# A change to a kernel

A Trainium2 kernel in raw Bass. Each change is traced through the code before it is run; then its result is given, and at the end why.

## The inputs

From the reference program:

~~~python
kernel_name = 'mk_adaln_d2_jaxref_r8_3ce3ea'
~~~

The reference program's inputs, by name, type and shape:

~~~text
L0_attn_x: float32 [16, 256, 128]
L0_attn_Wq: float32 [128, 128]
L0_attn_bq: float32 [128]
L0_attn_Wk: float32 [128, 128]
L0_attn_bk: float32 [128]
L0_attn_Wv: float32 [128, 128]
L0_attn_bv: float32 [128]
L0_attn_Wpos: float32 [128, 128]
L0_attn_Wout: float32 [128, 128]
L0_attn_bout: float32 [128]
L0_attn_u_bias: float32 [16, 8]
L0_attn_v_bias: float32 [16, 8]
L0_attn_ln_gamma: float32 [128]
L0_attn_ln_beta: float32 [128]
L0_ffn_router_w: float32 [8, 128]
L0_ffn_w_gate: float32 [8, 256, 128]
L0_ffn_w_up: float32 [8, 256, 128]
L0_ffn_w_down: float32 [8, 128, 256]
L0_c: float32 [16, 128]
L0_wmod: float32 [128, 768]
L1_attn_wq: float32 [128, 128]
L1_attn_bq: float32 [128]
L1_attn_wk: float32 [128, 128]
L1_attn_bk: float32 [128]
L1_attn_wv: float32 [128, 128]
L1_attn_bv: float32 [128]
L1_attn_wo: float32 [128, 128]
L1_attn_bo: float32 [128]
L1_ffn_w_gate: float32 [352, 128]
L1_ffn_w_up: float32 [352, 128]
L1_ffn_w_down: float32 [128, 352]
L1_c: float32 [16, 128]
L1_wmod: float32 [128, 768]
~~~

## The kernel

This version passes the check below. Parts that the changes do not touch are left out, as marked.

~~~python
import itertools
from contextlib import ExitStack
import numpy as np
import concourse.bass as bass
from concourse import mybir
F32 = mybir.dt.float32
F16 = mybir.dt.float16
I32 = mybir.dt.int32
ALU = mybir.AluOpType
ACT = mybir.ActivationFunctionType
AX_X = mybir.AxisListType.X
B, T, D = 16, 256, 128
H, DH = 16, 8
N = B * T
# ... lines 15 to 19 left out
NPOS = 2 * T - 1
ND = D + H
SCALE = float(DH) ** -0.5
C_POS, C_BD, C_ID, C_OWN, C_TOT = 0, 512, 640, 768, 784
WS = 64.0
VW = DH + 1
BANKS = (0, 4, 2, 6, 1, 5, 3, 7)
NAT_K, NAT_QV, NAT_QU = 0, 2, 4
FIRST = 3
# ... lines 29 to 45 left out
        self.eng, self.sem, self.n, self.base = eng, sem, 0, 0
# ... lines 47 to 52 left out
        self.eng, self.sem, self.n = eng, sem, 0
# ... lines 54 to 58 left out
def adaln_program(nc, a, out):
# ... lines 60 to 62 left out
    qv_d = nc.dram_tensor("queries_position", [H, 2, DH, N], F16, kind="Internal").ap()
    qu_d = nc.dram_tensor("queries_content", [H, 2, DH, N], F16, kind="Internal").ap()
    qvb_d = nc.dram_tensor("queries_position_batched", [128, N], F16, kind="Internal").ap()
# ... lines 66 to 71 left out
    def sem(name):
        return outer.enter_context(nc.semaphore(name))
    with outer:
        R1 = sb("R1", [128, N], F32, outer)
        R2 = sb("R2", [128, NT, D], F32, outer)
        CON = sb("CON", [128, C_TOT], F32, outer)
        MOD = [sb(f"MOD{l}", [128, 6, D], F32, outer) for l in range(2)]
        LNS = sb("LNS", [128, D], F32, outer)
        VEC3 = sb("VEC3", [128, 3], F32, outer)
# ... lines 81 to 83 left out
        XX = sb("XX", [128, 4 * N], F16, outer)
# ... lines 85 to 87 left out
        banks = [PS[:, i, :] for i in range(8)]
        XP, XC = ([XX[:, (2 * i + j) * N:(2 * i + j + 1) * N] for j in range(2)] for i in range(2))
        YP, YC = ([YY[:, (2 * i + j) * N // 2:(2 * i + j + 1) * N // 2] for j in range(2)] for i in range(2))
# ... lines 91 to 94 left out
        YPD, YCD = ([YY[:, 2 * N + T * (2 * i + j):2 * N + T * (2 * i + j + 1)] for j in range(2)] for i in range(2))
# ... lines 96 to 98 left out
        BY_BATCH = R1[:, :].rearrange("p (b i) -> p b i", b=B)
        NUM = R1[:, :].rearrange("p (b q s a) -> p q s a b", q=8, s=4, a=8)
        at = ExitStack()
        REG = sb("REG", [128, 12288], F32, at)
        COL = sb("COL", [128, 8], F32, at)
# ... lines 104 to 106 left out
        WQT, WKT, WPT, WVT, WOT = (sb(n, [128, 128], F32, at) for n in ("WQT", "WKT", "WPT", "WVT", "WOT"))
        NQB = sb("NQB", [128, N], F16, at)
        PT = sb("PT", [128, 2, 512], F16, at)
# ... lines 110 to 113 left out
        V = sb("V", [128, B * 2 * H * VW + 32], F32, at)
# ... lines 115 to 121 left out
        NAT = [REG[:, 2048 * j:2048 * j + 2048].bitcast(F16) for j in range(6)]
        OB = [REG[:, 11264 + 512 * j:11264 + 512 * j + 512] for j in range(2)]
        TMP = [REG[:, 10240 + 512 * j:10240 + 512 * j + 512] for j in range(2)]
        VB = V[:, 0:B * 2 * H * VW].rearrange("p (b j h e) -> p b j h e", b=B, j=2, e=VW)
# ... lines 126 to 179 left out
        ld_con, ld_pos, ld_w, ld_col = (sem(s) for s in ("ld_con", "ld_pos", "ld_w", "ld_col"))
# ... lines 181 to 184 left out
        khi_first, k_first, khi_out, k_out, qvb_out, qv_out, qu_out, pos_out, ones_set, w_low, hb_done, hi_done, x_high, f_round, l_tr, l_ev, root_done, centred, scale_done, mod_ready, bias_done, o_mul, l_mul = (sem(s) for s in ("khi_first", "k_first", "khi_out", "k_out", "qvb_out", "qv_out", "qu_out", "pos_out", "ones_set", "w_low", "hb_done", "hi_done", "x_high", "f_round", "l_tr", "l_ev", "root_done", "centred", "scale_done", "mod_ready", "bias_done", "o_mul", "l_mul"))
# ... lines 186 to 190 left out
        pe_prep, prep_done = sem("pe_prep"), sem("prep_done")
        h_ready, t_done, t_evac = sem("h_ready"), sem("t_done"), sem("t_evac")
        var_ready, rstd_ready = sem("var_ready"), sem("rstd_ready")
        proj, high_done, stage, v_mm, v_done = (sem(s) for s in ("proj", "high_done", "stage", "v_mm", "v_done"))
        zeroed = sem("zeroed")
        x_in = [sem(f"x_in{p}") for p in range(2)]
        y_in = [sem(f"y_in{p}") for p in range(2)]
        max_mm, max_done, neg_ready = (sem(s) for s in ("max_mm", "max_done", "neg_ready"))
# ... lines 199 to 213 left out
        f_ye, f_yg, x_round, f_xtr, f_wround = (sem(s) for s in ("f_ye", "f_yg", "x_round", "f_xtr", "f_wround"))
        stored = sem("stored")
        y_dense = [sem(f"y_dense{p}") for p in range(2)]
# ... lines 217 to 228 stand in the diff
            if kind == 1:
                return to.rearrange("p (i b) -> p i b", b=B), bank.rearrange("p (b i) -> p i b", b=B)
            return to, bank
        NORMS = ((1, 0), (1, 1), (1, 2), (2, 0), (1, 3), (2, 1), (2, 2), (2, 3))
        def turn(norm, q):
            return NORMS.index((norm, q)) + 1 if norm < 3 else 8 + 4 * (norm - 3) + q + 1
        FEATURES = [("q", c) for c in range(6)] + [("k", u) for u in range(8)] + [("q", 6), ("q", 7)] + [("k", u) for u in range(8, 16)]
# ... lines 236 to 242 stand in the diff
            return slice(b, b + 5, 4)
        def bursts(h):
            if h == 0:
                slots = [(k, 1, g) for g, k in enumerate((0, 1, 3, 4, 6, 7, 9, 10))]
# ... lines 247 to 254 stand in the diff
            for l in range(2):
                sp.dma_start(CTR[0:16, l, :], a[f"L{l}_c"]).then_inc(ld_c, 16)
            def quarter(q):
                for l in range(IL):
                    sp.dma_start(R2[B * l:B * (l + 1), 8 * q:8 * q + 8, :], x_tok[l][:, 8 * q:8 * q + 8]).then_inc(ld_x[q], 16)
# ... lines 260 to 264 left out
            for i, w in enumerate(("Wq", "Wk", "Wv", "Wpos", "Wout")):
                sp.dma_start(WN[:, i, :], a["L0_attn_" + w]).then_inc(ld_w, 16)
            quarter(3)
            for i, v in enumerate(("bq", "bk", "u_bias", "v_bias", "ln_gamma", "ln_beta")):
# ... lines 269 to 271 left out
                sp.dma_start(COL[:, i:i + 1], src).then_inc(ld_col, 16)
            sp.dma_start(CON[:, :C_BD], consts[:, :C_BD]).then_inc(ld_pos, 16)
            for dst, v in ((BVR, "bv"), (BOUT, "bout")):
                sp.dma_start(dst[:, :], a["L0_attn_" + v].partition_broadcast(128)).then_inc(ld_col, 16)
            def positions(h):
                p = h % 2
                src = pos_d[h]
                window = bass.AP(src.tensor, src.offset, [[64, 4], [512, 3 * DH], [1, 319]])
                sp.dma_start(TB[p][0:96, 0:319], window).then_inc(x_in[p], 16)
            def maximum_positions(h):
                p = h % 2
                src = pos_d[h, 0]
                window = bass.AP(src.tensor, src.offset, [[32, 8], [512, DH], [1, 287]])
                for half in range(2):
                    sp.dma_start(TM[p][64 * half:64 * half + 64, 0:287], window).then_inc(y_in[p], 16)
            def key_operands(h):
                sp.dma_start(KC[h % 2][0:96, :, :].rearrange("p c j -> p (c j)"),
                             k4_d[h].rearrange("w k d x -> (w k d) x")).then_inc(x_in[h % 2], 16)
# ... lines 290 to 298 stand in the diff
                        sp.dma_start(XP[p][to:to + 8, cols], NAT[NAT_QV + part][rows, cols]).then_inc(x_in[p], 16)
            def score_queries(h):
                p = h % 2
                both, high = qv_d[h].rearrange("k d x -> (k d) x"), qv_d[h, 0]
                for j in range(4):
                    cols = slice(1024 * (3 - j), 1024 * (3 - j) + 1024)
                    sp.dma_start(XP[p][24 * j:24 * j + 16, cols], both[:, cols]).then_inc(x_in[p], 16)
                    sp.dma_start(XP[p][24 * j + 16:24 * j + 24, cols], high[:, cols]).then_inc(x_in[p], 16)
                both, high = qu_d[h].rearrange("k d x -> (k d) x"), qu_d[h, 0]
                for w in range(4):
                    cols = slice(1024 * w, 1024 * w + 1024)
                    sp.dma_start(XC[p][24 * w:24 * w + 16, cols], both[:, cols]).then_inc(x_in[p], 16)
                    sp.dma_start(XC[p][24 * w + 16:24 * w + 24, cols], high[:, cols]).then_inc(x_in[p], 16)
            sp.wait_ge(prep_done, 4)
# ... lines 313 to 364 stand in the diff
                    key_operands(h + 1)
                    score_queries(h + 1)
            sp.wait_ge(max_mm, 8 * H)
# ... lines 368 to 372 left out
            for i, w in enumerate(("wq", "wk", "wv", "wo")):
# ... lines 374 to 379 left out
            sp.wait_ge(ev_done, H)
            sp.wait_ge(den_in, 16 * (H - 2))
            sp.dma_start(den_d[p].rearrange("(g x) -> g x", g=4), EV[p][DH:128:32, :]).then_inc(t_den_out, 16)
            sp.wait_ge(t_den_out, 16)
            sp.wait_ge(rec_out, 16 * (H - 2))
            sp.dma_start(RC[p][:, :], den_d[p].rearrange("(p x) -> p x", p=128)).then_inc(t_den_in, 16)
            sp.wait_ge(rec_ready, H)
            sp.wait_ge(rec_in, 64 * (H - 2))
            sp.dma_start(rec_d[p].rearrange("(p x) -> p x", p=128), RC[p][:, :]).then_inc(t_rec_out, 16)
            sp.wait_ge(t_rec_out, 16)
            sp.wait_ge(norm_done, H - 2)
# ... lines 391 to 394 left out
            for g in range(4):
                sp.dma_start(R1[DH * h:DH * h + DH, :].rearrange("p (c g x) -> p c g x", c=4, g=4)[:, :, g],
                             EV[p][32 * g:32 * g + DH, :].rearrange("p (c x) -> p c x", c=4)).then_inc(t_num_out, 16)
            sp.wait_ge(zeroed, 9)
# ... lines 399 to 405 left out
            for c in range(NT // 4 - 1):
                sp.wait_ge(f_out, 2 * c + 2)
                for l in range(IL):
                    sp.dma_start(out_tok[l][:, 4 * c:4 * c + 4, :],
                                 R2[B * l:B * (l + 1), 4 * c:4 * c + 4, :]).then_inc(stored, 16)
            sp.wait_ge(f_out, PAIRS)
            for l in range(IL):
                sp.dma_start(out_tok[l][:, NT - 4:NT - 1, :], R2[B * l:B * (l + 1), NT - 4:NT - 1, :]).then_inc(stored, 16)
            sp.wait_ge(f_out, U)
            for l in range(IL // 2):
                sp.dma_start(out_tok[l][:, NT - 1:, :], R2[B * l:B * (l + 1), NT - 1:, :]).then_inc(stored, 16)
            sp.wait_ge(stored, 16 * IL * (NT // 4) + 16 * IL // 2)
        @block.gpsimd
        def _(gp):
            gp.memset(LN[:, 5, :], -0.5).then_inc(zeroed, 1)
            gp.memset(LN[:, 6, :], float(np.exp(1.0))).then_inc(zeroed, 1)
            gp.wait_ge(zeroed, 2)
# ... lines 423 to 428 stand in the diff
                gp.tensor_tensor(LN[:, 2, tiles], LN[:, 1, tiles], LN[:, 5, tiles], ALU.pow).then_inc(root_done, 1)
                gp.wait_ge(root_done, turn(n, q))
                gp.tensor_tensor(LN[:, 3, tiles], LN[:, 0, tiles], LN[:, 2, tiles], ALU.mult).then_inc(rstd_ready, 1)
            def residual_bias(bias, gate, x, done):
                gp.tensor_tensor(bias, bias, gate, ALU.mult).then_inc(bias_done, 1)
                gp.wait_ge(bias_done, done)
                for c in range(8):
                    t = x[:, 4 * c:4 * c + 4, :]
                    last = gp.tensor_tensor(t, t, bias.unsqueeze(1).to_broadcast([128, 4, D]), ALU.add)
                last.then_inc(bias_done, 1)
                gp.wait_ge(bias_done, done + 1)
            def residual(products, x, tmp, done):
                for c in range(8):
                    gp.wait_ge(products, c + 1)
                    gp.tensor_tensor(R2[:, 4 * c:4 * c + 4, :], tmp[c % 2].rearrange("p (n d) -> p n d", n=4),
# ... lines 444 to 463 stand in the diff
            gp.wait_ge(h_ready, 8)
            gp.wait_ge(ld_col, 128)
            residual_bias(BOUT[:, :], MOD[0][:, 2, :], R2, 1)
            def sums_to_dram(h):
                gp.wait_ge(ev_done, h + 1)
                gp.dma_start(den_d[h % 2].rearrange("(g x) -> g x", g=4), EV[h % 2][DH:128:32, :]).then_inc(den_out, 16)
                gp.wait_ge(den_out, 16 * (h + 1))
                gp.dma_start(RC[h % 2][:, :], den_d[h % 2].rearrange("(p x) -> p x", p=128)).then_inc(den_in, 16)
            def normalise(h):
# ... lines 473 to 482 left out
                for g in range(4):
                    gp.dma_start(R1[DH * h:DH * h + DH, :].rearrange("p (c g x) -> p c g x", c=4, g=4)[:, :, g],
                                 EV[p][32 * g:32 * g + DH, :].rearrange("p (c x) -> p c x", c=4)).then_inc(num_out, 16)
# ... lines 486 to 488 left out
            gp.wait_ge(max_mm, 8 * H)
            gp.memset(FN, 0.0).then_inc(zeroed, 1)
            for q in range(4):
                for c in (2 * q, 2 * q + 1):
                    gp.wait_ge(o_mul, c + 1)
                    gp.tensor_tensor(R2[:, 4 * c:4 * c + 4, :], TMP[c % 2].rearrange("p (n d) -> p n d", n=4),
                                     R2[:, 4 * c:4 * c + 4, :], ALU.add).then_inc(o_add, 1)
# ... lines 496 to 507 left out
            def expert_residual(tc):
                gp.wait_ge(acc_free, tc + 1)
                x4 = R2[:, 4 * tc:4 * tc + 4, :]
                gp.tensor_tensor(x4, x4, ACC2[:, :, :], ALU.add).then_inc(moe_added, 1)
# ... lines 512 to 515 left out
            def low_hidden(tc, k):
                gp.wait_ge(hi_done, 16 * tc + k + 1)
                gp.tensor_tensor(HH[k % 4][:, 1, :], HB[k % 2][:, :], HH[k % 4][:, 0, :], ALU.subtract).then_inc(h_odd, 1)
# ... lines 519 to 543 left out
            def linear_residual(c):
                gp.wait_ge(l_mul, c + 1)
                gp.tensor_tensor(R2[:, 4 * c:4 * c + 4, :], EX[c % 2][:, :].rearrange("p (n d) -> p n d", n=4),
                                 R2[:, 4 * c:4 * c + 4, :], ALU.add).then_inc(l_od, 1)
# ... lines 548 to 561 left out
            def output(m):
# ... lines 563 to 568 left out
                gp.tensor_tensor(x, x, y, ALU.add).then_inc(f_out, 1)
# ... lines 570 to 586 left out
        def _(act):
            A = nc.scalar.activation
            act.wait_ge(pe_prep, 1)
            for l in range(2):
                A(CTR[:, l, 0:16], banks[l][:, 0:16], ACT.Silu).then_inc(act_s, 1)
            def centre_quarter(n, q, src, done):
                act.wait_ge(rstd_ready, turn(n, q))
                for t in range(8 * q, 8 * q + 8):
                    last = A(HN[:, t, :], src[:, t, :], ACT.Identity, bias=LN[:, 3, t:t + 1], scale=LN[:, 2, t:t + 1])
                    if t % 4 == 3:
                        last.then_inc(done, 1)
            def transposed_quarter(q):
                for c in (2 * q, 2 * q + 1):
                    act.wait_ge(t_done, c + 1)
                    A(BY_BATCH[:, :, 32 * c:32 * c + 32], banks[4 + c % 2].rearrange("p (i b) -> p b i", b=B), ACT.Identity,
                      bias=COL[:, 5:6], scale=COL[:, 4:5]).then_inc(t_evac, 1)
# ... lines 603 to 612 stand in the diff
                centre_quarter(1, q, R2, centred)
            centre_quarter(2, 0, HN, h_ready)
# ... lines 615 to 618 left out
            centre_quarter(2, 1, HN, h_ready)
            projected(0)
# ... lines 621 to 632 stand in the diff
                row = XC[n % 2][96:97, :].rearrange("p (r m c t a) -> p r c t m a", r=2, m=64, c=2, t=2)
                for r in range(2):
                    for c in range(2):
                        act.dma_start(row[:, r, c, half], NEG[half][64 * c:64 * c + 64, 8 * r:8 * r + 8]).then_inc(neg_in[half], 16)
            def first_content_queries(h):
                p, rows = h % 2, slice(DH * h, DH * h + DH)
                for w in range(4):
                    for k, part in enumerate(PARTS):
                        to = 24 * w + 8 * k
                        act.dma_start(XC[p][to:to + 8, 1024 * w:1024 * w + 1024],
                                      NAT[NAT_QU + part][rows, 1024 * w:1024 * w + 1024]).then_inc(x_in[p], 16)
            def widened(h, pieces):
                p = h % 2
                for piece in pieces:
                    j = piece % 8
                    if piece == 0:
                        act.wait_ge(y_dense[p], Y_DENSE * (h // 2 + 1))
                        act.wait_ge(max_mm, 8 * (h - 1))
                    if piece < 8:
                        to, queries = YP[p][:, :].rearrange("p (n s a) -> p s n a", n=8, s=8)[:, j], \
                            YPD[p].rearrange("p (n a) -> p n a", n=8)
                    else:
                        to, queries = YC[p][:, T * j:T * j + T], YCD[p]
                    last = A(to, queries, ACT.Copy, scale=CON[:, C_OWN + 8 - 8 * (piece // 8) + j:C_OWN + 9 - 8 * (piece // 8) + j])
                    if piece % 2:
                        last.then_inc(y_wide[p], 1)
            act.wait_ge(high_done, 24)
            act.dma_start(qu_d[0:FIRST, 0], NAT[NAT_QU][0:FIRST * DH, :]).then_inc(qu_first, 16)
            act.wait_ge(zeroed, 8)
            act.wait_ge(stage, 24)
# ... lines 663 to 665 left out
            for h in range(H):
                for u in range(8):
# ... lines 668 to 671 left out
                    elif u == 0:
                        act.wait_ge(khi_out, 16)
# ... lines 674 to 679 stand in the diff
                    if u in (3, 6) and h + 1 < H:
                        shift_row(h + 1, (u - 3) // 3)
            for c in range(12):
# ... lines 683 to 685 left out
                A(W2[w][:, 0, k4, :], t, ACT.Copy, scale=WS).then_inc(m_ev, 1)
            act.wait_ge(m_tr, 13)
            A(RT2[:, 0, :], banks[4][:, 0:E], ACT.Copy, scale=WS).then_inc(m_ev, 1)
            act.wait_ge(num_out, 64 * (H - 1))
            act.wait_ge(t_num_out, 64)
            for c in range(8):
                if c >= 2:
                    act.wait_ge(o_mm, c - 1)
                A(OB[c % 2].rearrange("p (q a b) -> p q a b", q=4, a=8), NUM[:, c % 2::2, c // 2], ACT.Copy).then_inc(o_in, 1)
# ... lines 695 to 700 left out
            def expert_input(c):
                act.wait_ge(t_done, 8 + c + 1)
                A(XH[:, 0, 512 * c:512 * c + 512], banks[6 + c % 2], ACT.Copy).then_inc(t_evac, 1)
            def linear_input(c):
                act.wait_ge(t_done, 16 + c + 1)
                A(BY_BATCH[:, :, 32 * c:32 * c + 32], banks[6 + c % 2].rearrange("p (i b) -> p b i", b=B), ACT.Copy)\
                    .then_inc(t_evac, 1)
            def feed_weights(part):
                act.wait_ge(f_tr, part + 1)
                if part == 0:
                    A(WGU, PS[:, 6:8, 0:FF], ACT.Copy).then_inc(f_ev, 1)
                else:
                    A(WD1[:, 0:2, :], banks[6][:, 0:256].rearrange("p (c d) -> p c d", c=2), ACT.Copy)
                    A(WD1[0:96, 2, :], banks[6][0:96, 256:384], ACT.Copy).then_inc(f_ev, 1)
            def high_hidden(tc, k):
                act.wait_ge(hb_done, 16 * tc + k + 3)
                act.wait_ge(y_mm, 8 * tc + k // 2 + 1)
                A(HH[k % 4][:, 0, :], HB[k % 2][:, :], ACT.Copy).then_inc(hi_done, 1)
# ... lines 719 to 740 left out
            for tc in range(8):
                for k in range(16):
                    act.wait_ge(gu_mm, 16 * tc + k + 1)
                    act.wait_ge(hb_done, 16 * tc + k + 1)
                    A(SG[k % 2][:, :], banks[k % 2][:, :], ACT.Silu, scale=1.0 / WS).then_inc(sg_done, 1)
# ... lines 746 to 750 left out
            def query_parts(c):
# ... lines 752 to 756 left out
                A(RL[n % 2][:, :], banks[c % 2], ACT.Relu, bias=BQ1).then_inc(l_ex, 1)
            def key_parts(u):
# ... lines 759 to 762 left out
                A(RL[n % 2][:, 0:256].rearrange("p (t d) -> p t d", t=2), k, ACT.Relu).then_inc(l_ex, 1)
# ... lines 764 to 782 left out
            def stationary(m):
# ... lines 784 to 787 left out
                A(XT[v][:, 0:n, :], banks[7][:, 0:128 * n].rearrange("p (u t) -> p u t", u=n), ACT.Copy).then_inc(f_xt, 1)
            def silu_gate(m):
                act.wait_ge(f_gu, m + 1)
                n = UNITS[m][1]
                A(SGP[:, 0:n, :], gate_up[:, 0:n, 0], ACT.Silu).then_inc(f_sg, 1)
            def evacuate_hidden(m):
# ... lines 794 to 800 left out
                A(HT[v][0:96, 0:n, 2, :], t[0:96, 0:n, 2], ACT.Copy).then_inc(f_hv, 1)
            def evacuate_output(m):
# ... lines 803 to 807 left out
                A(YB[v][:, 0:n, :], banks[6][:, 0:128 * n].rearrange("p (u d) -> p u d", u=n), ACT.Copy).then_inc(f_ye, 1)
# ... lines 809 to 826 left out
            for l in range(IL // 2, IL):
                act.dma_start(out_tok[l][:, NT - 1:, :], R2[B * l:B * (l + 1), NT - 1:, :]).then_inc(stored_last, 16)
            act.wait_ge(stored_last, 16 * IL // 2)
        @block.tensor
        def _(pe):
            mm, tr = nc.tensor.matmul, nc.tensor.transpose
# ... lines 833 to 836 left out
            last.then_inc(pe_prep, 1)
            pe.wait_ge(prep_done, 1)
            for l in range(2):
                pe.wait_ge(ld_mod[l], 16)
                mm(banks[2 * l], CTR[:, l, :], WMOD[l][:, 0:512], start=True, stop=True)
                mm(banks[2 * l + 1][:, 0:256], CTR[:, l, :], WMOD[l][:, 512:768], start=True, stop=True).then_inc(pe_prep, 1)
            pe.wait_ge(ld_w, 80)
            for i in range(4):
                last = tr(banks[6][:, 128 * i:128 * i + 128], WN[:, i, :], ident)
# ... lines 846 to 859 stand in the diff
                    BY_BATCH[:, batch_pair(chunk), :])[kind],
                   start=True, stop=True).then_inc(proj, 1)
            for q in range(4):
                transposes(2 * q)
                transposes(2 * q + 1)
                if q == 0:
                    pe.wait_ge(prep_done, 3)
                if q < 2:
# ... lines 868 to 889 stand in the diff
                    pe.wait_ge(y_in[p], Y_LOADS * (h // 2 + 1))
                    pe.wait_ge(y_wide[p], 8 * (h // 2 + 1))
                if h:
                    pe.wait_ge(max_done, n)
                elif g >= 2:
                    pe.wait_ge(max_done, g - 1)
                yp = YP[p][:, :].rearrange("p (m a) -> p a m", a=32)
                yc = YC[p][:, :].rearrange("p (m a) -> p a m", a=32)
                for i in range(2):
                    tiles = [(slice(64 * r, 64 * r + 64), 16 * c + 2 * g + i, banks[bank + r][64 * c:64 * c + 64, T * i:T * i + T])
                             for r in range(2) for c in range(2)]
                    for rows, a, o in tiles:
                        mm(o, yp[rows, a], TM[p][rows, 31 - a:31 - a + T], start=True, stop=False)
                    for rows, a, o in tiles:
                        last = mm(o, yc[rows, a], KM[p][rows, :], start=False, stop=True)
                last.then_inc(max_mm, 1)
            def scores(h, k):
                p, g = h % 2, 8 * h + k // 2
                jt, bank = k // 8, BANKS[k % 8]
# ... lines 909 to 914 stand in the diff
                    pe.wait_ge(exp_done, g - 1)
                o = ST[g % 2][:, k % 2, :]
                o_pos = o.rearrange("p (b s a) -> p a s b", s=4, a=8)
                xp = XP[p][:, :].rearrange("p (s a b) -> p a s b", s=4, b=B)
                for a in range(8):
                    y0 = 128 * jt - (8 * bank + a) + 63
                    mm(o_pos[:, a], TB[p][0:96, y0:y0 + 128], xp[0:96, 8 * bank + a], start=(a == 0), stop=False,
                       skip_group_check=True)
                xc = XC[p][:, :].rearrange("p (w c s k a) -> p c k w s a", w=4, c=4, s=4, k=8)
                for c in range(4):
                    last = mm(o[:, 128 * c:128 * c + 128].rearrange("p (b s a) -> p b s a", b=4, s=4),
                              KC[p][0:97, c, 128 * jt:128 * jt + 128], xc[0:97, c, bank],
# ... lines 927 to 929 left out
            def context_part(h, jt, half):
                if half == 0:
                    pe.wait_ge(exp_done, 8 * h + 4 * jt + 4)
# ... lines 933 to 939 stand in the diff
                    v0 = ((b * 2 + jt) * H + h) * VW
                    last = mm(PV[32 * g:32 * g + 32, c, :].rearrange("p (q x) -> p q x", q=8), V[:, v0:v0 + 32], p[:, b],
# ... lines 942 to 946 left out
            for h in range(H):
# ... lines 948 to 961 left out
            pe.wait_ge(max_done, 8 * H)
# ... lines 963 to 979 left out
            def expert_transposes(c):
# ... lines 981 to 985 left out
                last.then_inc(t_done, 1)
            def linear_transposes(c):
                pe.wait_ge(h_ready, 16 + c + 1)
# ... lines 989 to 995 stand in the diff
                    last = tr(banks[6 + c % 2][:, 128 * j:128 * j + 128], HN2[:, 4 * c + j, :], ident)
                last.then_inc(t_done, 1)
# ... lines 998 to 1004 stand in the diff
                            last = tr(banks[6 + w][:, 128 * c:128 * c + m], FN[0:m, 384 * w + 128 * c:384 * w + 128 * c + 128],
                                      ident[0:m, 0:m])
# ... lines 1007 to 1052 left out
            pe.sem_inc(y_mm, 2)
# ... lines 1054 to 1057 left out
            for tc in range(8):
                for k in range(16):
                    experts_up(tc, k)
                    if k % 2 == 0:
# ... lines 1062 to 1065 left out
                        elif tc:
                            expert_down(tc - 1, E - 2 + k // 2)
                    beside(tc, k)
            expert_down(7, E - 2)
            expert_down(7, E - 1)
# ... lines 1071 to 1077 stand in the diff
            def keys_values(u):
                if u >= 2:
                    pe.wait_ge(l_kvd, 2 * (u - 2) + 2)
                jt = u // 8
                for t in range(2):
                    last = mm(banks[2 + u % 2][:, 256 * t:256 * t + 256], BY_BATCH[:, 2 * (u % 8) + t, 128 * jt:128 * jt + 128],
# ... lines 1084 to 1196 left out
        def _(ve):
            TT, TS, STT = nc.vector.tensor_tensor, nc.vector.tensor_scalar, nc.vector.scalar_tensor_tensor
            step = Chain(ve, dve)
            ve.sem_inc(hb_done, 2)
# ... lines 1201 to 1215 left out
            def quarter_statistics(q, done, count):
# ... lines 1217 to 1240 left out
                STT(var, var, 1.0 / D, t, ALU.mult, ALU.add).then_inc(var_ready, 1)
                yield
            def quarter_modulated(order, q, dst, scale, shift, ready=h_ready):
# ... lines 1244 to 1248 left out
                for c in (2 * q, 2 * q + 1):
                    t = dst[:, 4 * c:4 * c + 4, :]
                    norm.wait()
                    TT(t, t, shift.unsqueeze(1).to_broadcast([128, 4, D]), ALU.add).then_inc(ready, 1)
                    yield
            def quantised(x, m, s, am, chain, done):
# ... lines 1255 to 1273 left out
                STT(m, s, 1.5 * 2 ** 22, m, ALU.max, ALU.subtract).then_inc(done, 1)
                yield
            def feed_weights():
                ve.wait_ge(ld_ff, 80)
                for part, (lo, nb) in enumerate(((0, 48), (768, FF // 16))):
                    w = FN[:, lo:lo + 16 * nb].rearrange("p (k s) -> p k s", s=16)
                    t = [b[:, 0:16 * nb].rearrange("p (k s) -> p k s", s=16) for b in (WS0, WS1)]
                    if part:
                        ve.wait_ge(f_w, part)
                    yield from quantised(w, t[0], t[1], [v[:, 0:nb] for v in WAM], norm, f_wround)
                    ve.wait_ge(f_wround, part + 1)
                    TT(w, t[0], WAM[2][:, 0:nb].unsqueeze(2).to_broadcast([128, nb, 16]), ALU.mult).then_inc(f_w, 1)
# ... lines 1286 to 1300 left out
            def modulation(l):
                ve.wait_ge(pe_prep, 2 + l)
# ... lines 1303 to 1307 left out
            def gates(l):
                for m in (2, 5):
                    gate, sign = MOD[l][:, m, :], LNS[:, :]
                    step(TS(sign, gate, 0.0, 2.0, ALU.is_ge, ALU.mult))
                    step(STT(gate, gate, -1.0, gate, ALU.mult, ALU.max))
                    step(TS(gate, gate, 0.25, None, ALU.max))
                    step(STT(gate, sign, -1.0, gate, ALU.add, ALU.mult))
# ... lines 1315 to 1320 left out
            last.then_inc(prep_done, 1)
# ... lines 1322 to 1333 left out
            step(TT(VEC3[:, 2:3], COL[:, 0:1], COL[:, 2:3], ALU.add))
            step(TS(VEC3[:, 1:3], VEC3[:, 1:3], SCALE, None, ALU.mult))
            nc.vector.tensor_copy(VEC3[:, 0:1], COL[:, 1:2]).then_inc(prep_done, 1)
            ve.wait_ge(pe_prep, 4)
            nc.vector.tensor_copy(WPT[:, :], banks[6][:, 384:512])
            TS(WQT[:, :], banks[6][:, 0:128], SCALE, None, ALU.mult)
            nc.vector.tensor_copy(WKT[:, :], banks[6][:, 128:256])
            nc.vector.tensor_copy(WVT[:, :], banks[6][:, 256:384])
            step(nc.vector.tensor_copy(WOT[:, :], banks[7][:, 0:128]))
            ve.sem_inc(prep_done, 1)
# ... lines 1344 to 1368 stand in the diff
                nc.vector.tensor_reduce(MX[h % 2][:, :].rearrange("p (r a) -> p r a", r=2)[:, :, 2 * g:2 * g + 2],
                                        PS[:, bank:bank + 2, :].rearrange("p r (i j) -> p r i j", i=2), AX_X, ALU.max)\
                    .then_inc(max_done, 1)
            def negate(h, half):
                ve.wait_ge(max_done, 8 * h + 4 * half + 4)
                if h:
                    ve.wait_ge(neg_in[half], 64 * h)
                TS(NEG[half][:, :].rearrange("p (r a) -> p r a", r=2),
                   MX[h % 2][:, :].rearrange("p (r a) -> p r a", r=2)[:, :, 8 * half:8 * half + 8],
                   -1.0, None, ALU.mult).then_inc(neg_ready, 1)
            def evacuate_context(h):
# ... lines 1380 to 1382 left out
                elif h == 0:
                    ve.wait_ge(qu_out, 32)
# ... lines 1385 to 1388 left out
            def widened(h, piece):
                p = h % 2
                if piece == 0:
                    ve.wait_ge(y_dense[p], Y_DENSE)
                j = 2 * (piece % 4)
                if piece < 4:
                    to = YP[p][:, :].rearrange("p (n s a) -> p s n a", n=8, s=8)[:, j:j + 2]
                    queries = YPD[p].rearrange("p (n a) -> p n a", n=8).unsqueeze(1).to_broadcast([128, 2, 8, 32])
                    own = OWN[:, 8 + j:10 + j].unsqueeze(2).unsqueeze(3).to_broadcast([128, 2, 8, 32])
                else:
                    to = YC[p][:, :].rearrange("p (n t) -> p n t", n=8)[:, j:j + 2]
                    queries = YCD[p].unsqueeze(1).to_broadcast([128, 2, T])
                    own = OWN[:, j:j + 2].unsqueeze(2).to_broadcast([128, 2, T])
                TT(to, queries, own, ALU.mult).then_inc(y_wide[p], 1)
            def burst(h, g):
# ... lines 1404 to 1416 stand in the diff
                    if h and k == 3:
                        evacuate_context(h - 1)
                    if h and k == 11:
                        inverse_sums(h - 1)
            def weights_low(chunks):
                for c in chunks:
# ... lines 1423 to 1425 left out
                    STT(W2[w][:, 1, k4, :], t, WS, W2[w][:, 0, k4, :], ALU.mult, ALU.subtract).then_inc(w_low, 1)
# ... lines 1427 to 1433 left out
            TT(EV[p_end], EV[p_end], RB[p_end], ALU.mult).then_inc(t_norm, 1)
            weights_low(range(8, 12))
            ve.wait_ge(m_ev, 13)
            STT(RT2[:, 1, :], banks[4][:, 0:E], WS, RT2[:, 0, :], ALU.mult, ALU.subtract).then_inc(w_low, 1)
            def gate_projection(c, bank, gate, tmp, product, added):
                if c >= 2:
                    ve.wait_ge(added, c - 1)
                TT(tmp.rearrange("p (n d) -> p n d", n=4), bank.rearrange("p (n d) -> p n d", n=4),
                   gate.unsqueeze(1).to_broadcast([128, 4, D]), ALU.mult).then_inc(product, 1)
            def attention_gate(c):
                ve.wait_ge(o_mm, c + 1)
# ... lines 1445 to 1451 stand in the diff
                tiles = slice(16 * half, 16 * half + 16)
                wide = [128, 16, E]
# ... lines 1454 to 1459 left out
                gate(TS(l0, lg[:, 0], 1.0 / WS, None, ALU.mult))
# ... lines 1461 to 1464 left out
                for onehot, best, place in ((l1, top, rank), (l3, gap, rank2)):
                    gate.wait()
                    if onehot is l1:
                        ve.sem_inc(lg_read, 1)
# ... lines 1469 to 1487 left out
                TT(gap, gap, top, ALU.subtract).then_inc(gap_ready, 1)
# ... lines 1489 to 1506 left out
                TS(combine, combine, 1.0 / WS, None, ALU.mult).then_inc(weights_ready, 1)
# ... lines 1508 to 1726 left out
~~~

## The check

Each version is built for the chip and then run in the instruction-level simulator with its race detector on. The run must end, and the outputs must be finite and agree with the reference within bounds. A version can fail by a data race, a semaphore race, a deadlock, NaN or inf, wrong values, a read of memory that it has not written, or a refusal by the build. The simulator fills memory that was never written with NaN and refuses most reads of bytes that still belong to an earlier tile.

## Change 1, to the kernel above

~~~diff
--- before.py
+++ after.py
@@ -217,12 +217,13 @@
         y_wide = [sem(f"y_wide{p}") for p in range(2)]
         qvb_first, qu_first = sem("qvb_first"), sem("qu_first")
         l_feat, stored_last = sem("l_feat"), sem("stored_last")
+        t_evac_dve, batched, content_first = sem("t_evac_dve"), sem("batched"), sem("content_first")
         block = outer.enter_context(nc.Block())
         x_tok = a["L0_attn_x"].rearrange("b (n l) d -> l b n d", l=IL)
         out_tok = out.rearrange("b (n l) d -> l b n d", l=IL)
         def projection(c):
-            kind, chunk = (1, c) if c < 4 else (0, c - 4) if c < 12 else (1, c - 8) if c < 16 else (2, c - 16)
-            return kind, chunk, banks[c % 6]
+            kind, chunk = (1, c) if c < 6 else (0, c - 6) if c < 14 else (1, c - 8) if c < 16 else (2, c - 16)
+            return kind, chunk, banks[c if c < 4 else (0, 1, 4, 5, 2, 3)[(c - 4) % 6]]
         def natural(c, part):
             kind, chunk, bank = projection(c)
             to = NAT[2 * kind + part][:, 512 * chunk:512 * chunk + 512]
@@ -236,7 +237,7 @@
         def feature(kind, n):
             return FEATURES.index((kind, n))
         PARTS = (0, 1, 0)
-        X_FIRST, X_LOADS = (16 * (12 + 12 + 2), 16 * (8 + 8 + 2)), 16 * (8 + 8 + 2)
+        X_FIRST, X_LOADS = (16 * (12 + 12 + 2), 16 * (12 + 2)), 16 * (8 + 8 + 2)
         Y_LOADS, Y_DENSE = 16 * 3, 16 * 2
         def batch_pair(chunk):
             b = 8 * (chunk % 2) + chunk // 2
@@ -247,8 +248,10 @@
             else:
                 slots = [(2 * g - 4, h + 1, g) for g in range(2, 8)]
             return [slot for slot in slots + [(12, h + 2, 0), (14, h + 2, 1)] if slot[1] < H]
+        def value_bank(c):
+            return banks[(6, 7, 4, 5, 6, 7, 0, 1)[c]]
         def maximum_banks(h, g):
-            return 6 if h == 0 and g % 2 else 4
+            return 2 if h == 0 and g % 2 else 4
         @block.sync
         def _(sp):
             sp.dma_start(CON[:, C_BD:], consts[:, C_BD:]).then_inc(ld_con, 16)
@@ -290,9 +293,9 @@
             def maximum_keys(h):
                 sp.dma_start(KM[h % 2][:, :], khi_d[DH * h:DH * h + DH, :].rearrange("d (n j) -> n d j", n=B))\
                     .then_inc(y_in[h % 2], 16)
-            def first_position_queries(h):
+            def first_position_queries(h, strips):
                 p, rows = h % 2, slice(DH * h, DH * h + DH)
-                for j in range(4):
+                for j in strips:
                     cols = slice(1024 * (3 - j), 1024 * (3 - j) + 1024)
                     for k, part in enumerate(PARTS):
                         to = 24 * j + 8 * k
@@ -313,52 +316,59 @@
             for k, part in enumerate((0, 0, 1)):
                 sp.dma_start(pos_d[:, k, :, 0:NPOS], PT[:, part, 0:NPOS]).then_inc(pos_out, 16)
             sp.wait_ge(pos_out, 48)
-            def maximum_stationaries(h):
+            def dense_position_queries(h):
                 sp.dma_start(YPD[h % 2], qvb_d[DH * h:DH * h + DH, :].rearrange("d (k x) -> k d x", x=T)).then_inc(y_dense[h % 2], 16)
+            def dense_content_queries(h):
                 sp.dma_start(YCD[h % 2], qu_d[h, 0].rearrange("d (n t) -> n d t", n=B)).then_inc(y_dense[h % 2], 16)
             first = slice(0, FIRST * DH)
             sp.wait_ge(zeroed, 8)
             for h in range(2):
                 positions(h)
                 maximum_positions(h)
-            sp.wait_ge(high_done, 12)
+            sp.wait_ge(high_done, 14)
             sp.dma_start(khi_d[first, :], NAT[NAT_K][first, :]).then_inc(khi_first, 16)
-            sp.wait_ge(high_done, 16)
-            sp.dma_start(qvb_d[first, :], NQB[first, :]).then_inc(qvb_first, 16)
-            sp.wait_ge(khi_first, 16)
-            maximum_keys(0)
-            sp.wait_ge(stage, 12)
+            sp.wait_ge(stage, 14)
             for h in range(2):
                 for k, part in enumerate((0, 0, 1)):
                     sp.dma_start(k4_d[h, :, k].rearrange("w d x -> d w x"),
                                  NAT[NAT_K + part][DH * h:DH * h + DH, :].rearrange("p (w x) -> p w x", w=4)).then_inc(k_first, 16)
-            sp.wait_ge(qvb_first, 16)
-            sp.wait_ge(qu_first, 16)
-            maximum_stationaries(0)
-            sp.wait_ge(stage, 16)
-            first_position_queries(0)
+            sp.wait_ge(batched, 8)
+            sp.dma_start(qvb_d[first, :], NQB[first, :]).then_inc(qvb_first, 16)
+            sp.wait_ge(khi_first, 16)
+            maximum_keys(0)
             sp.wait_ge(k_first, 16 * 6)
             key_operands(0)
+            sp.wait_ge(qvb_first, 16)
+            dense_position_queries(0)
+            sp.wait_ge(stage, 16)
+            first_position_queries(0, range(2))
+            sp.wait_ge(qu_first, 16)
+            dense_content_queries(0)
+            first_position_queries(0, range(2, 4))
             maximum_keys(1)
-            maximum_stationaries(1)
+            dense_position_queries(1)
+            dense_content_queries(1)
             key_operands(1)
+            sp.wait_ge(y_wide[0], 8)
+            dense_position_queries(2)
+            dense_content_queries(2)
+            first_position_queries(1, range(4))
             sp.wait_ge(max_mm, 8)
             maximum_positions(2)
             maximum_keys(2)
-            maximum_stationaries(2)
-            sp.wait_ge(qv_out, 32)
-            sp.wait_ge(qu_out, 32)
-            score_queries(1)
             for h in range(1, H):
                 if h == 1:
                     sp.wait_ge(khi_out, 16)
                     sp.wait_ge(k_out, 16 * 12)
                     sp.wait_ge(qvb_out, 16)
+                    sp.wait_ge(qv_out, 32)
+                    sp.wait_ge(qu_out, 32)
                 if h + 2 < H:
                     sp.wait_ge(max_mm, 8 * h + 8)
                     maximum_positions(h + 2)
                     maximum_keys(h + 2)
-                    maximum_stationaries(h + 2)
+                    dense_position_queries(h + 2)
+                    dense_content_queries(h + 2)
                 if h + 1 < H:
                     sp.wait_ge(st_mm, 8 * h)
                     positions(h + 1)
@@ -423,6 +433,8 @@
             for t in KC:
                 gp.memset(t[96:97, :, :], 1.0).then_inc(zeroed, 1)
             gp.wait_ge(zeroed, 4)
+            for t in (*XP, *XC):
+                gp.memset(t[:, :].bitcast(F32), 0.0).then_inc(zeroed, 1)
             def quarter_root(n, q):
                 tiles = slice(8 * q, 8 * q + 8)
                 gp.wait_ge(var_ready, turn(n, q))
@@ -444,20 +456,33 @@
                                      x[:, 4 * c:4 * c + 4, :], ALU.add).then_inc(done, 1)
             for n, q in NORMS:
                 quarter_root(n, q)
-            for t in (*XP, *XC):
-                gp.memset(t[:, :].bitcast(F32), 0.0).then_inc(zeroed, 1)
             gp.memset(V[:, :], 1.0).then_inc(ones_set, 1)
+            def batched_queries(c):
+                chunk = projection(c)[1]
+                gp.wait_ge(high_done, c + 1)
+                for r in range(2):
+                    last = gp.tensor_copy(
+                        NQB[:, 2048 * r + 256 * (7 - chunk):2048 * r + 256 * (8 - chunk)].rearrange("p (w c i) -> p w c i", w=2, c=4),
+                        NAT[NAT_QV][:, 512 * chunk:512 * chunk + 512].rearrange("p (i c w) -> p w c i", c=4, w=4)[:, 2 * r:2 * r + 2])
+                last.then_inc(batched, 1)
+            for c in (*range(6), 14, 15):
+                batched_queries(c)
             rest = slice(FIRST * DH, 128)
-            gp.wait_ge(high_done, 12)
+            gp.wait_ge(khi_first, 16)
+            gp.wait_ge(k_first, 16 * 6)
             gp.dma_start(khi_d[rest, :], NAT[NAT_K][rest, :]).then_inc(khi_out, 16)
-            gp.wait_ge(stage, 12)
             for k, part in enumerate((0, 0, 1)):
                 for w in range(4):
                     gp.dma_start(k4_d[2:H, w, k], NAT[NAT_K + part][2 * DH:128, 1024 * w:1024 * w + 1024]).then_inc(k_out, 16)
-            gp.wait_ge(stage, 24)
+            gp.wait_ge(x_in[0], X_FIRST[0])
             for part in range(2):
-                gp.dma_start(qv_d[1:H, part], NAT[NAT_QV + part][DH:128, :]).then_inc(qv_out, 16)
-            for part, h in ((0, FIRST), (1, 1)):
+                gp.dma_start(qv_d[2:H, part], NAT[NAT_QV + part][2 * DH:128, :]).then_inc(qv_out, 16)
+            for w in range(4):
+                for k, part in enumerate(PARTS):
+                    to = 24 * w + 8 * k
+                    gp.dma_start(XC[1][to:to + 8, 1024 * w:1024 * w + 1024],
+                                 NAT[NAT_QU + part][DH:2 * DH, 1024 * w:1024 * w + 1024]).then_inc(content_first, 16)
+            for part, h in ((0, FIRST), (1, 2)):
                 gp.dma_start(qu_d[h:H, part], NAT[NAT_QU + part][DH * h:128, :]).then_inc(qu_out, 16)
             gp.dma_start(qvb_d[rest, :], NQB[rest, :]).then_inc(qvb_out, 16)
             gp.wait_ge(mod_ready, 1)
@@ -603,10 +628,6 @@
             def projected(c):
                 kind, chunk, bank = projection(c)
                 act.wait_ge(proj, c + 1)
-                if kind == 1:
-                    for r in range(2):
-                        A(NQB[:, 2048 * r + 256 * (7 - chunk):2048 * r + 256 * (8 - chunk)].rearrange("p (w c i) -> p w c i", w=2, c=4),
-                          bank.rearrange("p (c w i) -> p w c i", c=4, w=4)[:, 2 * r:2 * r + 2], ACT.Identity, bias=VEC3[:, 1:2])
                 A(*natural(c, 0), ACT.Identity, bias=VEC3[:, kind:kind + 1]).then_inc(high_done, 1)
             for q in range(3):
                 act.wait_ge(ld_x[q], 128)
@@ -621,12 +642,8 @@
             projected(1)
             transposed_quarter(1)
             centre_quarter(2, 2, HN, h_ready)
-            projected(2)
-            projected(3)
-            transposed_quarter(2)
             centre_quarter(2, 3, HN, h_ready)
-            transposed_quarter(3)
-            for c in range(4, 24):
+            for c in range(2, 24):
                 projected(c)
             def shift_row(n, half):
                 act.wait_ge(neg_ready, 2 * n + half + 1)
@@ -674,6 +691,7 @@
                         act.wait_ge(k_out, 16 * 12)
                     elif u == 4:
                         act.wait_ge(qv_out, 32)
+                        act.wait_ge(x_in[1], X_FIRST[1])
                     A(P[jt][:, 1024 * up:1024 * up + 1024].rearrange("p (k x) -> p k x", k=2), ST[u % 2], ACT.Exp).then_inc(exp_done, 1)
                     if u < 5 and h + 2 < H:
                         widened(h + 2, range((0, 4, 7, 10, 13)[u], (4, 7, 10, 13, 16)[u]))
@@ -846,14 +864,18 @@
             tr(banks[7][:, 0:128], WN[:, 4, :], ident).then_inc(pe_prep, 1)
             def transposes(c):
                 pe.wait_ge(h_ready, c + 1)
-                if c >= 2:
+                if c >= 6:
+                    pe.wait_ge(t_evac_dve, c - 5)
+                elif c >= 2:
                     pe.wait_ge(t_evac, c - 1)
                 for j in range(4):
                     last = tr(banks[4 + c % 2][:, 128 * j:128 * j + 128], HN[:, 4 * c + j, :], ident)
                 last.then_inc(t_done, 1)
             def project(c):
                 kind, chunk, bank = projection(c)
-                if c >= 6:
+                if c in (4, 5):
+                    pe.wait_ge(stage, c - 3)
+                elif c >= 8:
                     pe.wait_ge(stage, c - 5)
                 mm(bank, (WKT, WQT, WQT)[kind][:, :],
                    (BY_BATCH[:, batch_pair(chunk), :], BY_BATCH[:, :, 32 * chunk:32 * chunk + 32],
@@ -868,22 +890,29 @@
                     pe.wait_ge(t_evac, 2 * q + 2)
                     project(2 * q)
                     project(2 * q + 1)
-            pe.wait_ge(ld_pos, 16)
-            mm(banks[7][:, 0:NPOS], WPT[:, :], CON[:, C_POS:C_POS + NPOS], start=True, stop=True).then_inc(pe_prep, 1)
-            pe.wait_ge(t_evac, 8)
-            for c in range(4, 24):
+                if q == 1:
+                    pe.wait_ge(ld_pos, 16)
+                    mm(banks[7][:, 0:NPOS], WPT[:, :], CON[:, C_POS:C_POS + NPOS], start=True, stop=True).then_inc(pe_prep, 1)
+            for c in (4, 5):
+                pe.wait_ge(t_evac_dve, c - 3)
+                project(c)
+            pe.wait_ge(t_evac_dve, 4)
+            for c in range(6, 24):
                 project(c)
             pe.wait_ge(prep_done, 4)
             for c in range(8):
-                if c >= 2:
-                    pe.wait_ge(v_done, c - 1)
+                if c in (2, 3):
+                    pe.wait_ge(stage, 20)
+                elif c in (4, 5):
+                    pe.wait_ge(v_done, c - 3)
+                elif c >= 6:
+                    pe.wait_ge(stage, 24)
                 for j in range(4):
                     b, jt = 2 * c + j // 2, j % 2
-                    last = mm(banks[6 + c % 2][:, 128 * j:128 * j + 128],
+                    last = mm(value_bank(c)[:, 128 * j:128 * j + 128],
                               BY_BATCH[:, b, 128 * jt:128 * jt + 128], WVT[:, :], start=True, stop=True)
                 last.then_inc(v_mm, 1)
-            pe.wait_ge(stage, 24)
-            pe.wait_ge(v_done, 8)
+            pe.wait_ge(v_done, 4)
             def maximum_scores(h, g):
                 p, n, bank = h % 2, 8 * h + g, maximum_banks(h, g)
                 if g == 0:
@@ -909,6 +938,12 @@
                 if k == 0:
                     pe.wait_ge(x_in[p], X_FIRST[p] + X_LOADS * (h // 2))
                     pe.wait_ge(neg_in[0], 64 * (h + 1))
+                    if h == 0:
+                        pe.wait_ge(v_done, 6)
+                    elif h == 1:
+                        pe.wait_ge(content_first, 16 * 12)
+                elif h == 0 and k == 2:
+                    pe.wait_ge(max_done, 8)
                 elif k == 4:
                     pe.wait_ge(neg_in[1], 64 * (h + 1))
                 if k % 2 == 0 and g >= 2:
@@ -933,7 +968,7 @@
                     if jt == 0 and h:
                         pe.wait_ge(ev_done, h)
                     elif jt == 0:
-                        pe.wait_ge(max_done, 8)
+                        pe.wait_ge(v_done, 8)
                 p = P[jt].rearrange("p (q b x) -> p b q x", q=8, b=B)
                 for b in range(8 * half, 8 * half + 8):
                     c, g = b // 4, b % 4
@@ -989,7 +1024,7 @@
                 if c == 0:
                     pe.wait_ge(lg_read, 2)
                 elif c >= 2:
-                    pe.wait_ge(t_evac, 16 + c - 1)
+                    pe.wait_ge(t_evac, 12 + c - 1)
                 if c == 2:
                     pe.wait_ge(f_ev, 2)
                 for j in range(4):
@@ -998,7 +1033,7 @@
             def feed_transposes(part):
                 pe.wait_ge(f_w, part + 1)
                 if part == 0:
-                    pe.wait_ge(t_evac, 16 + 2)
+                    pe.wait_ge(t_evac, 12 + 2)
                     for w in range(2):
                         for c in range(3):
                             m = (128, 128, 96)[c]
@@ -1071,7 +1106,7 @@
             pe.wait_ge(ld_l1, 128)
             q_bi = QT[:, :].rearrange("p (b i) -> p b i", b=B)
             def queries(c):
-                pe.wait_ge(t_evac, 16 + c + 1)
+                pe.wait_ge(t_evac, 12 + c + 1)
                 if c >= 2:
                     pe.wait_ge(l_ex, feature("q", c - 2) + 1)
                 mm(banks[c % 2], L1W[:, 0, :], BY_BATCH[:, :, 32 * c:32 * c + 32], start=True, stop=True).then_inc(l_q, 1)
@@ -1344,25 +1379,33 @@
             for q in (2, 3):
                 modulated(q)
                 statistics(HN, slice(8 * q, 8 * q + 8))
-            ve.wait_ge(pe_prep, 5)
-            step(nc.vector.tensor_copy(PT[:, 0, 0:NPOS], banks[7][:, 0:NPOS]))
-            step(TT(PT[:, 1, 0:NPOS], banks[7][:, 0:NPOS], PT[:, 0, 0:NPOS], ALU.subtract))
-            ve.sem_inc(prep_done, 1)
-            for c in range(24):
+            def transposed(c):
+                ve.wait_ge(t_done, c + 1)
+                TS(BY_BATCH[:, :, 32 * c:32 * c + 32], banks[4 + c % 2].rearrange("p (i b) -> p b i", b=B),
+                   COL[:, 4:5], COL[:, 5:6], ALU.mult, ALU.add).then_inc(t_evac_dve, 1)
+            def low_parts(c):
                 kind, chunk, bank = projection(c)
                 low, product = natural(c, 1)
                 ve.wait_ge(high_done, c + 1)
                 STT(low, product, VEC3[:, kind:kind + 1], natural(c, 0)[0],
                     ALU.add, ALU.subtract).then_inc(stage, 1)
-            for l in range(2):
-                gates(l)
-            ve.sem_inc(mod_ready, 1)
-            ve.wait_ge(ones_set, 1)
-            for c in range(8):
+            def values(c):
                 ve.wait_ge(v_mm, c + 1)
-                TT(VB[:, 2 * c:2 * c + 2, :, :, 0:DH], banks[6 + c % 2].rearrange("p (b j h e) -> p b j h e", b=2, j=2, e=DH),
+                TT(VB[:, 2 * c:2 * c + 2, :, :, 0:DH], value_bank(c).rearrange("p (b j h e) -> p b j h e", b=2, j=2, e=DH),
                    BVR[:, :].rearrange("p (h e) -> p h e", e=DH).unsqueeze(1).unsqueeze(1).to_broadcast([128, 2, 2, H, DH]),
                    ALU.add).then_inc(v_done, 1)
+            low_parts(0)
+            low_parts(1)
+            transposed(4)
+            transposed(5)
+            ve.wait_ge(pe_prep, 5)
+            step(nc.vector.tensor_copy(PT[:, 0, 0:NPOS], banks[7][:, 0:NPOS]))
+            step(TT(PT[:, 1, 0:NPOS], banks[7][:, 0:NPOS], PT[:, 0, 0:NPOS], ALU.subtract))
+            ve.sem_inc(prep_done, 1)
+            transposed(6)
+            transposed(7)
+            for c in range(2, 24):
+                low_parts(c)
             def maximum(h, g):
                 bank = maximum_banks(h, g)
                 ve.wait_ge(max_mm, 8 * h + g + 1)
@@ -1404,13 +1447,31 @@
                 maximum(h, g)
                 if g % 4 == 3:
                     negate(h, g // 4)
-            for piece in range(8):
+            ve.wait_ge(ones_set, 1)
+            values(0)
+            values(1)
+            widened(0, 0)
+            widened(0, 1)
+            values(2)
+            values(3)
+            for piece in range(2, 8):
                 widened(0, piece)
             for g in range(8):
                 burst(0, g)
-                widened(1, g)
+                if g == 3:
+                    values(6)
+                    values(7)
+            values(4)
+            values(5)
+            for piece in range(8):
+                widened(1, piece)
             for h in range(H):
                 for k in range(16):
+                    if h == 0 and k == 2:
+                        gates(0)
+                        ve.sem_inc(mod_ready, 1)
+                    elif h == 1 and k == 11:
+                        gates(1)
                     for follows, head, g in bursts(h):
                         if follows == k:
                             burst(head, g)
@@ -1445,7 +1506,7 @@
                 gate_projection(c, banks[2 + c % 2], MOD[0][:, 2, :], TMP[c % 2], o_mul, o_add)
             def expert_low(c):
                 cols = slice(512 * c, 512 * c + 512)
-                ve.wait_ge(t_evac, 8 + c + 1)
+                ve.wait_ge(t_evac, 4 + c + 1)
                 TT(XH[:, 1, cols], banks[6 + c % 2], XH[:, 0, cols], ALU.subtract).then_inc(x_high, 1)
             gate = Later(ve, gate_dve)
             def gating(half):
~~~

### Trace

1. Inventory, in diff order.
- New semaphores `t_evac_dve`, `batched`, `content_first`. `projection` reorders c (6 of kind 1, 8 of kind 0, 2 of kind 1, 8 of kind 2) and its banks.
- `X_FIRST[1]` drops to 16*(12+2). `value_bank` is added; `maximum_banks` gives 2 instead of 6 for odd g of head 0.
- SP: the first loads are reordered, `score_queries(1)` is replaced by `first_position_queries(1, range(4))`, and waits move.
- Pool: the XP/XC memsets move up, `batched_queries` writes NQB, and XC[1] loads count on `content_first`.
- ACT: the NQB writes go, transposed quarters 2 and 3 go, and `x_in[1]` is awaited at u == 4.
- PE: new waits for transposes, projections, values and scores. DVE: `transposed`, `low_parts`, `values`, moved `gates`. Later `t_evac` counts drop by 4.

2. Projection banks. c = 0..3 use banks 0..3. From c = 4 the cycle is 0,1,4,5,2,3, so c = 4→0, 5→1, 6→4, 7→5, 8→2, 9→3, 10→0, 11→1, 12→4, 22→0, 23→1. Reuse: c=4 needs c=0 staged, `stage` ≥ 1 = c-3; c=5 needs 2. c=8 (bank 2, prior c=2) needs 3 = c-5; c=9 needs 4; c=10 (prior 4) needs 5; c=12 (prior 6) needs 7. All closed. c = 6 and 7 take banks 4 and 5, last used by transposes 6 and 7; `pe.wait_ge(t_evac_dve, 4)` closes them.

3. Transposes. Banks 4 + c%2. c=2..5 wait `t_evac` c-1, so 1..4, all given by ACT quarters 0 and 1. c=6 waits `t_evac_dve` ≥ 1, which is transposed(4), and c=7 waits 2. DVE's transposed(6) waits `t_done` 7. `h_ready` comes from `centre_quarter(2, ...)` on ACT, counts 1..8, now without interleaved projected(2).

4. Does the early order deadlock? PE: q=0 transposes 0,1; prep_done 3; t_evac 2; project 0,1. q=1: transposes 2,3; t_evac 4; project 2,3; pe_prep matmul in bank 7. q=2: transposes 4,5 need h_ready 6. q=3: 6,7 need t_evac_dve 1,2. ACT gives high_done 1,2, then centring, then projected(2). DVE gives its statistics for every quarter, low_parts(0), low_parts(1) on high_done 2, transposed(4), (5), PT, transposed(6), (7), then low_parts. The PT step waits pe_prep 5, issued before q=2. PE then project(4) waits stage 1. No cycle.

5. Which BY_BATCH data does each early projection read? Kind 1 uses `BY_BATCH[:, :, 32 * chunk:...]`, chunk c needing transposed(c); c=4 waits t_evac_dve 1, c=5 waits 2. Kind 0 uses batch_pair and needs all, closed by 4 plus t_evac 4 earlier. c=14, 15 give chunks 6 and 7 (c-8). Is the tuple order evaluated matching (WKT, WQT, WQT)[kind]? Yes, unchanged.

6. Bank 7 before PT: it held tr(WN 4), read by DVE's WOT copy before `prep_done`'s increment to 3 perhaps. The visible increments are: one after the CTR work, VEC3's, then WOT's. PE waits prep_done 3 in q == 0, so WOT's copy is done. Closed.

7. NQB on Pool. Source NAT[NAT_QV] viewed as "p (i c w)" sliced to "p w c i". natural(c) for kind 1 writes `to.rearrange("p (i b)")` from a bank of (b i). NAT column is i*16+b, i = 0..31, b = 0..15. The old NQB took bank (c w i), thus b = 4c+w. New: b = c*4+w from (i c w). Same. The old value was ACT's fp16 rounding of bank+VEC3[1], as NAT's high part is; for kind 1 the same bias VEC3[1]. Equal. Wait: `high_done` ≥ c+1 for c in 0..5, 14, 15; ACT posts in order. Pool reads SBUF fp16 only: legal. Pattern has 4 dims including partition (w, c, i): fine. For `batched` 8, SP then stores NQB. The Pool's last.then_inc is on r=1 only; the r=0 instruction precedes on the same engine. Each core starts its share of the next instruction after finishing its share of this one, so r=0's share is done on each core when all cores finish r=1. Closed.

8. SP's `high_done` 14: K projections are c = 6..13, so 14 covers K high. `stage` 14 covers K low. `stage` 16 covers all QV. batched 8 needs high_done 16. `khi_first`, `k_first` follow. Pool's `rest` K stores wait khi_first 16 (stored after high_done 14) and `k_first` 96, whose SP stores follow stage 14; 2 heads × 3 = 6 DMAs × 16 = 96. Low K for heads 2.. ready. Closed.

9. X_FIRST. x_in[0]: positions 1, key_operands 1, first_position 12, ACT's first_content_queries 12: 26 × 16. Holds. x_in[1]: positions(1), key_operands(1), 12 position loads: 14 × 16. Holds. Later loads for x_in[1] (head 3) are 8+8+2. Head 1 content is on content_first: 4·3 = 12 loads, 192. PE waits 16*12 at h == 1, k == 0. Good. Reads at head 1 of XC[1] row 96: neg_in, unchanged.

10. XC[1] writes versus the memset: the memsets are Pool's, the DMA Pool's too, but is there a wait? Zeroed counts: 2, then to 4 with KC, then XP/XC four to 8. Pool's DMA follows `gp.wait_ge(x_in[0], X_FIRST[0])`. x_in[0] complete implies SP passed `sp.wait_ge(zeroed, 8)`, so the memsets are done. Ordered.

11. Does the Pool wait on x_in[0] race another increment? Increments beyond 416 to x_in[0] come from SP positions(2) after st_mm 8, which needs head-0 scores. A DMA on the same semaphore past 416 could begin only after PE passed X_FIRST[0]; the threshold cannot be met by later ones since the first 416 were already complete. The ACT wait `x_in[1] ≥ X_FIRST[1]` at u == 4: head 0 and maybe later; positions(3) on x_in[1] needs st_mm 16, i.e. PE having passed x_in[1] ≥ 224. Fine. What is it for? NAT (REG) reuse: OB/TMP and P alias REG probably; P[jt] overwrites NAT. P lines are left out.

12. P over NAT. At u = 0 of head 0 ACT waits khi_out, with left-out lines before. REG is 12288 words; NAT j at 2048j. P[jt] of 8192 fp16 = 4096 words probably. P[0] = REG 0:4096 would cover NAT_K, NAT_K+1 and u=4 P[1] covers NAT_QV, whose readers include qv_out, first_position_queries(0) and (1), and NQB. These are met by x_in[0], x_in[1], qv_out 32. k_out 192 is printed among the waits at u=0 area ("act.wait_ge(k_out, 16*12)"), and the SP k_first stores precede k_out through Pool's wait, which explains that wait. EV over NAT_QU: `evacuate_context(0)` waits qu_out 32 on DVE. Is content_first covered there? EV/RB may alias REG 8192:... (NAT_QU, NAT 4 and 5). Head-1 content loads read NAT[4], NAT[5] by content_first. evacuate_context(0) runs at h=1,k=3 after context of head 0. PE context for head 0 may be issued after scores(1,0), whose wait is content_first; the PE order of scores and context is left out, and whether EV lies in REG is too. Two Pool DMA semaphores: qu_out at 32 and content_first at 192.13. Does that order exist? DVE evacuates head 0 at h = 1, k = 3, a slot placed after the next head's first scores, so the last context part likely follows PE's content_first wait. No printed line contradicts it; this rests open on left-out lines.

14. Position rounds and y loads. SP's dense queries: y_dense[0] gets qvb(0), qu(0) = 32, then head 2's after `y_wide[0] ≥ 8`, so YPD[0] was consumed (widened(0) on DVE counts 8). y_dense[0] wait Y_DENSE = 32 met by head 0's only. ACT's widened(2) awaits 64. qvb/qu for head 2 come from `first` heads 0..2: qvb_first, qu_first 16 awaited. SP blocks on y_wide[0] 8 before first_position_queries(1). Does DVE's widened(0, 2..7) depend on that? It needs y_dense[0] 32 and values(2), (3): no. Fine. y_wide[0] then rises again by ACT after max_mm; the wait at 8 is unambiguous.

15. Values. value_bank: c = 6,7,4,5,6,7,0,1. c=0,1 in banks 6,7: bank 7 was read by PT steps; PE waits prep_done 4. c=2,3 in banks 4,5: last projections there are c = 18 and 19 ((c-4)%6 = 2,3), stage 19, 20: wait 20. c=4,5 in 6,7: v_done 1,2. c=6,7 in 0,1: projections 22, 23, stage 24. Closed.

16. Maximum banks: head 0 uses 4,5 and 2,3. Banks 2,3 last held projections 20, 21; stage 24 awaited. Banks 4,5 held values 2,3; v_done 4 awaited. DVE order: values(0), (1), then (2), (3): four increments. v_done 6 needs values 6,7 at g == 3; v_done 8 after 4,5. Scores(0,0) uses ST[0], presumably banks 0,1, v_done ≥ 6 means values 0–3, 6, 7 done: right. ST[1] banks 2,3 wait max_done 8. PV (6,7) waits v_done 8.

17. Deadlock check: DVE burst(0,g) needs max_mm and negate; PE maximum 0 awaits v_done 4 and y_wide[0] 8. widened pieces 2..7 come after values(3). PE issues all values before maxima, and v_mm 8 is reached: c=4,5 need v_done 2, c=6 stage 24. DVE reaches them. ones_set is posted by Pool before batched_queries. Fine. widened(1) after burst: bursts(0) then need y_wide[1] 8. PE's scores(0,0) may run before it. KM/qu(1) loads come from SP, after content 0; SP needs nothing from DVE there.

18. gates moved: gates(0) at h=0,k=2; mod_ready follows, Pool waits 1 before BOUT bias. gates(1) uses LNS and MOD[1], read much later. ev/sums_to_dram on Pool follow after residual_bias; no loop, since DVE posts mod_ready before any Pool sums wait. `step` chains the last STT, so the sem_inc follows completion if Chain waits; its first hunk uses the same form.

19. t_evac counts: ACT now gives 4 rather than 8; expert_input adds 8 to 12, linear 8 to 20. Edited: expert_low 4+c+1, linear transposes 12+c-1, feed 12+2, queries 12+c+1. The expert transposes' wait (lines 981–985 left out) is not altered: bank 6+c%2, perhaps waits x_high, as XH low reads the bank last. Plausibly correct.

20. Numerics: DVE's affine with mult/add in fp32 matches ACT's affine closely. DVE reads PSUM, one tensor input, pointer scalars share fp32.

21. Weighing: the riskiest new access is the Pool load of XC[1] from NAT_QU on its own semaphore against later reuse of REG; for PE readers `pe.wait_ge(content_first, 16 * 12)` closes it. All bank handovers and counts traced close. The expected result is a pass, with a data race as the residual risk.

Verdict before the run: it passes the check (chance of passing: 77 in 100).

### Result

The version passed the check.

## Why change 1 passed

A near version failed with a data race:

~~~text
RaceCondition: Single-core race (core 0)
READ(XX) without proper synchronization with prior op WRITE(XX) that updates neg_in0 to 16, but this READ only waited on neg_in0 >= 0. The prior op is SDMA packets on HWDGE queue of Activation (qActDynamicHW) engines 0,1,2,3,4,5,6,7,8,9,10,11,12,13,14,15 (#13 on engine 0).
Prior Instruction I-1572 : ACT DMACopy wait:S[neg_ready]>=1 out=[dt.float16@XX_set+1581056:[[16384, 1], [32, 64], [1, 8]]] in=[dt.float16@NEG0_set:[[16, 64], [1, 1], [1, 8]]] queue=qActDynamicHW mode=Copy oob_is_err=True cce_op=AluOpType.bypass single_packet=False ant_dge_precooked=False  update:S[neg_in0]+=16
[cut]
~~~

From that version to this one:

~~~diff
--- before.py
+++ after.py
@@ -938,4 +938,5 @@
                 if k == 0:
                     pe.wait_ge(x_in[p], X_FIRST[p] + X_LOADS * (h // 2))
+                    pe.wait_ge(neg_in[0], 64 * (h + 1))
                     if h == 0:
                         pe.wait_ge(v_done, 6)
@@ -944,5 +945,4 @@
                 elif h == 0 and k == 2:
                     pe.wait_ge(max_done, 8)
-                    pe.wait_ge(neg_in[0], 64 * (h + 1))
                 elif k == 4:
                     pe.wait_ge(neg_in[1], 64 * (h + 1))
~~~

The tightest place is row 96 of XC, which carries the negated maxima. ACT writes it by DMA. Scores read it through `xc[0:97, c, bank]`.

In the row view `(r m c t a)`, `t` is `half`, and it equals the parity of the score bank. `BANKS` starts 0, 4, 2, 6, so k = 0..3 read half 0. From k = 4 the banks are 1, 5, 3, 7, so half 1 is read. Each half gets 2 × 2 DMAs per head, 4 × 16 = 64. `pe.wait_ge(neg_in[0], 64 * (h + 1))` under `k == 0` and the `neg_in[1]` wait at k = 4 therefore cover every read.

The near version moved the first wait into `elif h == 0 and k == 2`, the branch this change adds. k = 0 and 1 of head 0 then read half 0 with no wait, and later heads never wait on `neg_in[0]`. The message says "this READ only waited on neg_in0 >= 0". Its write offset fits: 1581056 − 96 × 16384 = 8192, the first column of XC[0] in row 96. The message does not name the reading instruction; a head 0 score matmul is likely.

The rule comes from code and message. The Trainium skill's DMA page adds that only the full increment shows the data has landed.

The trace in hindsight. The forecast was right. Steps 9 and 16 came nearest. Step 9 closed row 96 for head 1 only ("neg_in, unchanged"). Step 16 checked the `max_done` wait at k = 2. No step matched `BANKS` to the halves, which is the risk the near run exposes.

Step 12 is false in "P[jt] of 8192 fp16": each P[jt] receives four slices of 1024, so 4096 elements; its dtype is left out.

Left-out lines or guesses carry step 12 (P over NAT), step 13 (where EV lies, PE's order), step 16 (ST's banks, "presumably") and step 19 (lines 981–985).

The simulator pass settles steps 13 and 19 for the checker, with no race or hang reported. It settles nothing about the chip.

To carry over. When a change adds or reshapes branches around existing semaphore waits in a matmul loop, map each iteration's bank to the part of the operand row it reads, and check that the wait for that part stands before the first such iteration for every head.
